# A change to a kernel

A Trainium2 kernel in raw Bass. Each change is traced through the code before it is run; then its result is given, and at the end why.

## The inputs

The reference program's inputs, by name, type and shape:

~~~text
x: float32 [8, 100, 256]
ctx_2048: float32 [8, 1444, 256]
mask_1xSxS2_ff0: float32 [1, 100, 1444]
g_xattn: float32 [2]
g_ffn: float32 [2]
L0_xattn_Wq: float32 [256, 2048]
L0_xattn_bq: float32 [2048]
L0_xattn_Wk: float32 [256, 512]
L0_xattn_bk: float32 [512]
L0_xattn_Wv: float32 [256, 512]
L0_xattn_bv: float32 [512]
L0_xattn_Wo: float32 [2048, 256]
L0_xattn_qn_w: float32 [128]
L0_xattn_kn_w: float32 [128]
L0_ffn_gate_weight: float32 [8, 256]
L0_ffn_wi: float32 [8, 256, 1024]
L0_ffn_wo: float32 [8, 1024, 256]
L1_xattn_Wq: float32 [256, 256]
L1_xattn_bq: float32 [256]
L1_xattn_Wkv: float32 [256, 512]
L1_xattn_bkv: float32 [512]
L1_xattn_Wp: float32 [256, 256]
L1_xattn_bp: float32 [256]
L1_ffn_Wr: float32 [8, 256]
L1_ffn_Wg: float32 [8, 176, 256]
L1_ffn_Wu: float32 [8, 176, 256]
L1_ffn_Wd: float32 [8, 256, 176]
L1_ffn_Wsg: float32 [352, 256]
L1_ffn_Wsu: float32 [352, 256]
L1_ffn_Wsd: float32 [256, 352]
~~~

## The kernel

This version passes the check below. Parts that the changes do not touch are left out, as marked.

~~~python
from contextlib import ExitStack
import numpy as np
import concourse.bass as bass
from concourse import mybir
F32 = mybir.dt.float32
BF16 = mybir.dt.bfloat16
I16 = mybir.dt.int16
I32 = mybir.dt.int32
ALU = mybir.AluOpType
ACT = mybir.ActivationFunctionType
AX = mybir.AxisListType
P = 128
BANK = 512
B = 8
S = 100
T = B * S
NT = -(-T // P)
TR = T - (NT - 1) * P
SE = 1444
D = 256
DC = D // P
LN_EPS = 1e-5
RMS_EPS = 1e-6
HUGE = 3.0e38
ROUND = 12582912.0
class Space:
    def __init__(self, nc, ctx, stage):
        self.nc, self.ctx, self.stage, self.sems = nc, ctx, stage, []
        ctx.callback(self.release)
    def release(self):
        if self.sems:
            self.nc.clear_and_free_semaphores(self.sems)
            self.nc.all_engine_barrier()
    def sb(self, name, shape, dt=F32):
        return self.ctx.enter_context(self.nc.sbuf_tensor(f"{self.stage}_{name}", shape, dt))
    def ps(self, name, shape, dt=F32):
        return self.ctx.enter_context(self.nc.psum_tensor(f"{self.stage}_{name}", shape, dt))
    def sem(self, name):
        self.sems.append(self.nc.alloc_semaphore(f"{self.stage}_{name}"))
        return self.sems[-1]
class Chain:
    def __init__(self, eng, sem, base=0):
        self.eng, self.sem, self.base, self.n = eng, sem, base, 0
    def __call__(self, ins):
        self.n += 1
        ins.then_inc(self.sem, 1)
        self.eng.wait_ge(self.sem, self.base + self.n)
def wait_apart(eng, sem, value, passed):
    eng.wait_ge(sem, value)
    eng.sem_inc(passed, 1)
def token_tiles(ap):
    full = ap[0:(NT - 1) * P, :].rearrange("(n p) d -> p n d", p=P)
    return full, ap[(NT - 1) * P:T, :]
def make_identity(pool, ident, zeroed, done):
    pool.memset(ident[:, :], 0.0).then_inc(zeroed, 1)
    pool.wait_ge(zeroed, 1)
    pool.affine_select(out=ident[:, :], in_=ident[:, :], compare_op=ALU.not_equal, fill=1.0, base=0,
                       pattern=[[-1, P]], channel_multiplier=1).then_inc(done, 1)
def constants(nc, ident, identb, ones):
    with ExitStack() as ctx:
        sp = Space(nc, ctx, "const")
        zeroed, zeroedb, made = sp.sem("zeroed"), sp.sem("zeroedb"), sp.sem("made")
        block = ctx.enter_context(nc.Block())
        @block.gpsimd
        def _(pool):
            make_identity(pool, ident, zeroed, made)
            make_identity(pool, identb, zeroedb, made)
            pool.memset(ones[:, :], 1.0).then_inc(made, 1)
# ... lines 69 to 73 left out
        add = sp.sb("add", [P, NT, D]) if add_src is not None else None
# ... lines 75 to 101 left out
        def _(act):
            if add is not None:
                act.wait_ge(loaded, 16 * n_loads)
                act.activation(g[:, 1:2], g[:, 0:1], ACT.Tanh).then_inc(tanhed, 1)
            if xnT is not None:
                act.wait_ge(var_ready, 1)
                act.activation(stat[:, 2, :], stat[:, 1, :], ACT.Sqrt).then_inc(sqrted, 1)
# ... lines 109 to 155 left out
NH, NKV, HD = 16, 4, 128
KC = -(-SE // P)
KR = SE - (KC - 1) * P
SOFT = float(HD) ** -0.5
def attention0(nc, ident, xnT, ctxT, mask, Wq, bq, Wk, bk, Wv, bv, Wo, qn_w, kn_w, out):
    G = NH // NKV
    parts = [(n * BANK, min(BANK, SE - n * BANK)) for n in range(-(-SE // BANK))]
    NP = len(parts)
    NJ = 8
    NSQ = KC * NKV + NH
    TG = 4
    NG = KC // TG
    rows_of = lambda c: P if c < KC - 1 else KR
    with ExitStack() as ctx:
# ... lines 170 to 183 left out
        KT = sp.sb("KT", [P, NKV, SE])
        V = sp.sb("V", [P, KC, NKV * HD])
        QO = sp.sb("QO", [P, NH, S])
        orow = sp.sb("orow", [S, NH, HD])
        prob = sp.sb("prob", [S, 2, SE])
        PT = sp.sb("PT", [P, NG, TG * S])
# ... lines 190 to 194 left out
        psum = sp.ps("banks", [P, 8, BANK])
        flat = psum[:, :, :].rearrange("p b n -> p (b n)")
        bank = [psum[:, i, :] for i in range(8)]
        SB = [bank[0:3], bank[3:6]]
        score_of = [flat[0:S, 0:SE], flat[0:S, 3 * BANK:3 * BANK + SE]]
        BPT, BO = bank[6], bank[7]
# ... lines 201 to 209 left out
        after = [[(False, c - 2)] if c >= 2 else [] for c in range(KC + 2)]
# ... lines 211 to 213 left out
        NUNIT = len(units)
        N_WEIGHTS = 16 * 10
        block = ctx.enter_context(nc.Block())
        @block.sync
        def _(sync):
# ... lines 219 to 228 left out
            def batch(b):
                sync.wait_ge(kv_ready, 2 * KC * b)
                sync.dma_start(cx[:, :, :], ctxT[:, :, bass.ds(b * SE, SE)].rearrange("c p n -> p c n")).then_inc(ctx_in, 16)
                sync.wait_ge(q_ready, 4 * b)
                sync.dma_start(xb[:, :, :], xnT[:, :, bass.ds(b * S, S)]).then_inc(x_in, 16)
            sync.dma_start(cx[:, :, :], ctxT[:, :, 0:SE].rearrange("c p n -> p c n")).then_inc(ctx_in, 16)
            sync.dma_start(xb[:, :, :], xnT[:, :, 0:S]).then_inc(x_in, 16)
# ... lines 236 to 243 left out
        def _(pool):
            with pool.Fori(0, B) as b:
                for c in range(KC):
                    n = rows_of(c)
                    wait_apart(pool, k_rs, KC * b + c + 1, passed)
                    for g in range(NKV):
                        i = pool.tensor_scalar(krow[0:n, c, g * HD:(g + 1) * HD], krow[0:n, c, g * HD:(g + 1) * HD],
                                               kstat[0:n, 3, c * NKV + g:c * NKV + g + 1], 0.0, ALU.mult, ALU.add)
                    i.then_inc(k_norm, 1)
        @block.tensor
        def _(pe):
            pe.wait_ge(weights, N_WEIGHTS)
            with pe.Fori(0, B) as b:
# ... lines 257 to 263 left out
                def project(c):
                    n = rows_of(c)
                    for j, w in enumerate((wk, wv)):
                        if c < 3:
                            pe.wait_ge(wo_evac, b)
                            pe.wait_ge(q_evac, 4 * b + (1 if c + j == 0 else 4))
                        else:
                            pe.wait_ge(kv_evac, 2 * KC * b + 2 * (c - 3) + j + 1)
                        for k in range(DC):
                            mm = pe.matmul(SB[j][c % 3][0:n, :], cx[:, k, c * P:c * P + n], w[:, k, :],
                                           start=(k == 0), stop=(k == DC - 1))
                        mm.then_inc(kv_ready, 1)
# ... lines 276 to 298 left out
                def scores(h, n):
                    if n == 0 and h >= 2:
                        pe.wait_ge(max_done, NH * b + h - 1)
                    at, w = parts[n]
                    mm = pe.matmul(SB[h % 2][n][0:S, 0:w], QO[:, h, :], KT[:, h // G, at:at + w],
                                   start=True, stop=True)
                    if n == NP - 1:
                        mm.then_inc(s_ready, 1)
                def turn(h, g):
                    if g == 0:
                        pe.wait_ge(exp_done, NH * b + h + 1)
                    pe.wait_ge(pt_evac, NG * NH * b + NG * h + g)
                    for j in range(TG):
                        c = TG * g + j
                        n = rows_of(c)
                        mm = pe.transpose(BPT[0:n, j * S:(j + 1) * S], prob[:, h % 2, c * P:c * P + n],
                                          ident[0:S, 0:S])
                    mm.then_inc(pt_ready, 1)
                def weigh(h, g):
                    if g == 0:
                        pe.wait_ge(o_evac, NH * b + h)
                    pe.wait_ge(pt_evac, NG * NH * b + NG * h + g + 1)
                    for j in range(TG):
                        c = TG * g + j
                        n = rows_of(c)
                        mm = pe.matmul(BO[0:S, 0:HD], PT[0:n, g, j * S:(j + 1) * S],
                                       V[0:n, c, (h // G) * HD:(h // G + 1) * HD],
                                       start=(c == 0), stop=(c == KC - 1))
                    mm.then_inc(pv_done, 1)
# ... lines 328 to 353 left out
        def _(dve):
# ... lines 355 to 359 left out
            with dve.Fori(0, B) as b:
# ... lines 361 to 366 left out
                for c in range(KC + 2):
                    if c >= 2:
                        at = (slice(0, rows_of(c - 2)), slice((c - 2) * NKV, (c - 1) * NKV))
                        dve.wait_ge(k_sd, KC * b + c - 1)
                        dve.reciprocal(kstat[at[0], 3, at[1]], kstat[at[0], 2, at[1]]).then_inc(k_rs, 1)
                    if c < KC:
                        n = rows_of(c)
# ... lines 374 to 393 left out
                    if c == 1:
                        dve.wait_ge(q_sd, b + 1)
                        dve.reciprocal(qstat[:, 3, :], qstat[:, 2, :]).then_inc(q_rs, 1)
                    if 2 <= c < 6:
                        hs = slice(4 * (c - 2), 4 * (c - 1))
                        dve.wait_ge(q_rs, b + 1)
                        dve.tensor_tensor(orow[:, hs, :], orow[:, hs, :],
                                          qstat[:, 3, hs].unsqueeze(2).to_broadcast([S, 4, HD]),
                                          ALU.mult).then_inc(q_norm, 1)
                def maximum(h):
                    wait_apart(dve, s_ready, NH * b + h + 1, passed)
                    if h >= 2:
                        wait_apart(dve, pt_ready, NG * NH * b + NG * (h - 1), passed)
                    dve.tensor_tensor_reduce(prob[:, h % 2, :], score_of[h % 2], maskt[:, :], 1.0, -HUGE,
                                             ALU.add, ALU.max, soft[:, 0, h:h + 1]).then_inc(max_found, 1)
                    dve.wait_ge(max_found, NH * b + h + 1)
                    dve.tensor_scalar(soft[:, 1, h:h + 1], soft[:, 0, h:h + 1], -1.0, None,
                                      ALU.mult).then_inc(max_done, 1)
                maximum(0)
                maximum(1)
                for h in range(NH):
                    dve.wait_ge(pt_ready, NG * NH * b + NG * h + 2)
                    dve.wait_ge(pv_done, NG * NH * b + max(NG * (h - 1) + 2, 0))
                    dve.tensor_copy(PT[:, 1, :], BPT[:, 0:TG * S]).then_inc(pt_evac, 1)
                    dve.wait_ge(exp_done, NH * b + h + 1)
                    dve.reciprocal(soft[:, 3, h:h + 1], soft[:, 2, h:h + 1]).then_inc(sum_turned, 1)
                    dve.wait_ge(pv_done, NG * NH * b + NG * (h + 1))
                    dve.wait_ge(sum_turned, NH * b + h + 1)
# ... lines 422 to 429 left out
        def _(act):
            act.wait_ge(set_up, 1)
            with act.Fori(0, B) as b:
                for h in range(NH):
                    if h % 4 == 0:
                        act.wait_ge(q_evac, 4 * b + h // 4 + 1)
                    act.wait_ge(squared, NSQ * b + max(h - NJ + 1, 0))
                    act.activation(junk[0:S, h % NJ, :], orow[:, h, :], ACT.Square,
                                   accum_out=qstat[:, 0, h:h + 1]).then_inc(squared, 1)
# ... lines 439 to 466 left out
                def exponential(h):
                    act.wait_ge(max_done, NH * b + h + 1)
                    act.activation(prob[:, h % 2, :], prob[:, h % 2, :], ACT.Exp, bias=soft[:, 1, h:h + 1],
                                   accum_out=soft[:, 2, h:h + 1]).then_inc(exp_done, 1)
                exponential(0)
                for h in range(NH):
                    for g in (0, 2):
                        act.wait_ge(pt_ready, NG * NH * b + NG * h + g + 1)
                        act.wait_ge(pv_done, NG * NH * b + max(NG * (h - 1) + g + 1, 0))
                        if g < NG - 1:
                            act.copy(PT[:, g, :], BPT[:, 0:TG * S]).then_inc(pt_evac, 1)
# ... lines 478 to 487 left out
CAP = int(np.floor(1.25 * T / E0))
CAP = max(CAP + CAP % 2, 4)
# ... lines 490 to 513 left out
def moe0(nc, ident, ones, xnT, xrow, gateT, wi, wo, out):
    HC = I0 // P
    W4 = 4 * CAP
    with ExitStack() as ctx:
        sp = Space(nc, ctx, "m0")
        gw = sp.sb("gw", [P, DC, E0])
        before = sp.sb("before", [P, P])
# ... lines 521 to 533 left out
        psum = sp.ps("banks", [P, 8, BANK])
# ... lines 535 to 546 left out
        def _(pool):
            pool.memset(before[:, :], 1.0).then_inc(pool_own, 1)
            pool.iota(slot_no[:, :], [[1, CAP]], 0, 0, allow_small_or_imprecise_dtypes=True).then_inc(set_up, 1)
            pool.iota(index_weight[:, :, :], [[0, NT], [-1, E0]], E0, 0,
                      allow_small_or_imprecise_dtypes=True).then_inc(set_up, 1)
            pool.memset(gate[:, 0], 0.0).then_inc(set_up, 1)
            pool.wait_ge(pool_own, 1)
            pool.affine_select(out=before[:, :], in_=before[:, :], compare_op=ALU.is_gt, fill=0.0, base=0,
                               pattern=[[1, P]], channel_multiplier=-1).then_inc(set_up, 1)
# ... lines 556 to 617 left out
        def _(act):
            act.wait_ge(to_exp, 1)
            act.activation(gate[:, 2], gate[:, 2], ACT.Exp).then_inc(exp_done, 1)
            with act.Fori(0, E0 // 2) as i:
                for j in range(2):
                    if j == 0:
                        act.wait_ge(e_ready, 2 * i)
                    for half in range(2):
                        act.wait_ge(h_ready, 4 * i + 2 * j + half + 1)
                        act.activation(hid[:, j, 4 * half:4 * half + 4, :].rearrange("p c s -> p (c s)"),
                                       bank[half + 2 * j][:, 0:W4], ACT.Gelu).then_inc(gelu_done, 1)
# ... lines 629 to 694 left out
TH = T // 2
def moe1(nc, ident, xnT, WrT, Wgu, Wd, out):
    FN = F1 // FC1
    with ExitStack() as ctx:
# ... lines 699 to 710 left out
        psum = sp.ps("banks", [P, 8, BANK])
# ... lines 712 to 718 left out
        NQ = FN * 2
        block = ctx.enter_context(nc.Block())
        @block.gpsimd
        def _(pool):
            pool.iota(index_weight[:, :, :], [[0, NT], [-1, E1]], E1, 0,
                      allow_small_or_imprecise_dtypes=True).then_inc(set_up, 1)
            pool.memset(gate[:, 0], 0.0).then_inc(set_up, 1)
            pool.memset(weight[:, :, E1:NX1], 1.0).then_inc(set_up, 1)
            pool.memset(acc[:, :, :], 0.0).then_inc(set_up, 1)
# ... lines 728 to 742 left out
        def _(act):
            act.wait_ge(to_exp, 1)
            act.activation(gate[:, 2], gate[:, 2], ACT.Exp).then_inc(exp_done, 1)
            with act.Fori(0, NX1 // 2) as i:
                for j in range(2):
# ... lines 748 to 789 left out
        def _(pe):
# ... lines 791 to 798 left out
            with pe.Fori(0, NX1 // 2) as i:
                for j in range(2):
                    pe.wait_ge(w_in, 64 * i + 32 * (j + 1))
                    for q in range(NQ):
                        c, half = q // 2, q % 2
                        m = NQ * j + q
                        for which, ready in ((0, g_ready), (1, u_ready)):
                            pe.wait_ge(gu_done, 2 * NQ * i + max(m - 1, 0))
                            for k in range(DC):
                                mm = pe.matmul(bank[2 * which + q % 2][0:FC1, 0:TH],
                                               wgu[:, j, k, which, c * FC1:(c + 1) * FC1],
                                               xnT[:, k, half * TH:(half + 1) * TH],
                                               start=(k == 0), stop=(k == DC - 1))
                            mm.then_inc(ready, 1)
                    pe.wait_ge(gu_done, 2 * NQ * i + NQ * (j + 1))
                    for n in range(NT):
                        rows = P if n < NT - 1 else TR
                        pe.wait_ge(o_done, 2 * NT * i + max(NT * j + n - 3, 0))
                        for c in range(FN):
                            mm = pe.matmul(bank[4 + n % 4][0:rows, 0:D], gu[:, c, n * P:n * P + rows],
# ... lines 819 to 822 left out
NR = 4
RK = B * SE // NR
CH = -(-RK // P)
CR = RK - (CH - 1) * P
NM = -(-RK // BANK)
LW = RK - (NM - 1) * BANK
LCH = -(-LW // P)
LN255 = float(np.log(255.0))
QT1 = T // P
NMAIN = H1 * QT1
NLEFT = H1 // 4
NTILE = NMAIN + NLEFT
def kv1(nc, ident, identb, ones, ctxT, Wkv, bkv, k_dram, v_dram, sv_dram):
    NPAIR = (CH + 1) // 2
    assert CH % 2 == 1 and NPAIR == 2 * NM
    shape_of = lambda u: (P, 2) if u < NPAIR - 1 else (CR, 1)
    C = H1 * HD1
    with ExitStack() as ctx:
        sp = Space(nc, ctx, "kv")
        w = sp.sb("w", [P, DC, 2 * C])
        bias = sp.sb("bias", [P, 2 * C])
# ... lines 844 to 869 left out
        width = [BANK] * (NM - 1) + [LW]
        @block.sync
        def _(sync):
            sync.dma_start(w[:, :, :], Wkv.rearrange("(c p) n -> p c n", p=P)).then_inc(w_in, 16)
            sync.dma_start(bias[:, :], bkv.to_broadcast([P, 2 * C])).then_inc(w_in, 16)
            with sync.Fori(0, NR) as r:
                for m in range(NM):
# ... lines 877 to 881 left out
                for m in range(NM):
                    sync.wait_ge(t_evac, NPAIR * r + 2 * (m + 1))
                    for i in range(4):
                        dst = k_dram.rearrange("(q i) (g r) n -> i g r q n", i=4, g=NR)
                        dst = dst[i, bass.ds(r, 1), :, :, m * BANK:m * BANK + width[m]].rearrange(
                            "a r q n -> (a r) q n")
                        sync.dma_start(dst, kT[32 * i:32 * i + 32, m % 2, :, 0:width[m]]).then_inc(stored_k[m % 2], 16)
            sync.wait_ge(sv_done, 1)
            sync.dma_start(sv_dram.rearrange("(c p) a -> p c a", p=P), vcol[:, :, 1:2],
                           allow_slow_non_contiguous=True).then_inc(stored, 16)
            for j in range(NR):
                sync.wait_ge(v_done, j + 1)
# ... lines 894 to 907 left out
            def lower(r, u):
                n, count = shape_of(u)
                kh = khat[0:n, u % 2, 0:count * C].rearrange("p (c h d) -> p c h d", c=count, h=H1)
                pool.wait_ge(hi_done, NPAIR * r + u + 1)
                for c in range(count):
                    i = pool.tensor_tensor(ksplit[0:n, u % 2, c, :, 1, :], kh[:, c], ksplit[0:n, u % 2, c, :, 0, :],
                                           ALU.subtract)
                i.then_inc(split, 1)
# ... lines 916 to 927 left out
        def _(pe):
# ... lines 929 to 931 left out
            with pe.Fori(0, NR) as r:
                def turn(u):
                    n, count = shape_of(u)
                    wait_apart(pe, split, NPAIR * r + u + 1, passed)
                    wait_apart(pe, t_evac, NPAIR * r + max(u - 1, 0), passed)
                    for c in range(count):
                        for q in range(4):
                            mm = pe.transpose(tps[:, u % 2, c, q, 0:n],
                                              ksplit[0:n, u % 2, c, 4 * q:4 * q + 4].rearrange("p h s d -> p (h s d)"),
                                              id16[0:n, 0:n])
                    mm.then_inc(turned, 1)
                for u in range(NPAIR):
                    n, count = shape_of(u)
                    if u % 2 == 0:
                        pe.wait_ge(cx_in[u // 2], 16 * (r + 1))
                    pe.wait_ge(k_evac, NPAIR * r + max(u - 1, 0))
                    pe.wait_ge(v_evac, NPAIR * r + max(u - 1, 0))
                    for c in range(count):
                        at = (2 * u + c) * P
# ... lines 951 to 970 left out
        def _(act):
            def out_of_psum(r, u):
                n, count = shape_of(u)
                m = u // 2
                if u % 2 == 0:
                    act.wait_ge(stored_k[m % 2], 16 * 4 * (NM // 2 * r + m // 2))
                act.wait_ge(turned, NPAIR * r + u + 1)
                at = (u % 2) * 2 * P
                act.copy(kT[:, m % 2, :, at:at + count * n].rearrange("p q (c n) -> p c q n", c=count),
                         tps[:, u % 2, 0:count, :, 0:n]).then_inc(t_evac, 1)
            with act.Fori(0, NR) as r:
                for u in range(NPAIR):
                    n, count = shape_of(u)
                    act.wait_ge(kv_ready, NPAIR * r + u + 1)
                    act.wait_ge(v_added, NPAIR * r + max(u - 1, 0))
                    act.copy(vraw[0:n, u % 2, 0:count, :], vps[0:n, u % 2, 0:count, :]).then_inc(v_evac, 1)
                    act.wait_ge(khat_done, NPAIR * r + u + 1)
                    act.wait_ge(turned, NPAIR * r + max(u - 1, 0))
                    act.copy(ksplit[0:n, u % 2, 0:count, :, 0, :].rearrange("p c h d -> p (c h) d"),
                             khat[0:n, u % 2, 0:count * C].rearrange("p (g d) -> p g d", d=HD1)).then_inc(hi_done, 1)
# ... lines 991 to 995 left out
        def _(dve):
            dve.wait_ge(w_in, 32)
            OWN = 5
            with dve.Fori(0, NR) as r:
                own = Chain(dve, own_, (OWN * NPAIR) * r)
                for u in range(NPAIR):
# ... lines 1002 to 1015 left out
                    own(dve.tensor_scalar(k_, k_, ROUND, ROUND, ALU.add, ALU.subtract))
                    dve.wait_ge(split, NPAIR * r + max(u - 1, 0))
                    dve.tensor_tensor(by_head(kh), by_head(k_),
                                      st[:, 1, 0:H].unsqueeze(2).to_broadcast([n, H, HD1]),
# ... lines 1020 to 1023 left out
            dve.tensor_reduce(vmax[:, :], vrow[:, :, :].rearrange("p c d -> p d c"), AX.X, ALU.max,
                              apply_absolute_value=True).then_inc(vm_ready, 1)
            dve.wait_ge(vt_ready, 1)
            own(dve.tensor_reduce(vcol[:, :, 0], xps[:, 0, 0:C].rearrange("p (k n) -> p k n", k=DC), AX.X, ALU.max))
# ... lines 1028 to 1042 left out
def q1(nc, ident, xnT, Wq, bq, q_dram, nsq_dram, nsql_dram):
    C = H1 * HD1
    scale = float(HD1) ** -0.5
    with ExitStack() as ctx:
        sp = Space(nc, ctx, "q1")
        w = sp.sb("w", [P, DC, C])
        bias = sp.sb("bias", [P, C])
# ... lines 1050 to 1055 left out
        psum = sp.ps("qp", [P, 4, BANK])
# ... lines 1057 to 1064 left out
        def _(sync):
            sync.dma_start(w[:, :, :], Wq.rearrange("(c p) n -> p c n", p=P)).then_inc(w_in, 16)
            sync.dma_start(bias[:, :], bq.to_broadcast([P, C])).then_inc(w_in, 16)
            sync.wait_ge(nsq, 1)
            sync.dma_start(nsq_dram, nsq_t[:, :, :].rearrange("p h n -> p (h n)")).then_inc(stored, 16)
            sync.dma_start(nsql_dram, st[0:TR, 3, NT - 1, :]).then_inc(stored, 16)
            for h in range(H1):
                sync.wait_ge(t_evac, h + 1)
                sync.dma_start(q_dram[h], qT[:, h % 2, :]).then_inc(stored_q[h % 2], 16)
            sync.wait_ge(stored, 32)
            for i in range(2):
                sync.wait_ge(stored_q[i], 16 * H1 // 2)
        @block.gpsimd
        def _(pool):
            pool.tensor_copy(id16[:, :], ident[:, :]).then_inc(id_done, 1)
            pool.memset(q[:, NT - 1, :], 0.0).then_inc(id_done, 1)
# ... lines 1081 to 1096 left out
                    mm = pe.transpose(tps[h % 2][:, n * P:n * P + rows],
                                      qrep[0:rows, n, h].rearrange("p s d -> p (s d)"), id16[0:rows, 0:rows])
                mm.then_inc(turned, 1)
        @block.scalar
        def _(act):
            for h in range(H1):
                act.wait_ge(turned, h + 1)
                if h >= 2:
                    act.wait_ge(stored_q[h % 2], 16 * (h // 2))
                act.copy(qT[:, h % 2, :], tps[h % 2][:, :]).then_inc(t_evac, 1)
        @block.vector
        def _(dve):
            own = Chain(dve, own_)
            dve.wait_ge(w_in, 32)
            dve.wait_ge(id_done, 2)
            for n in range(NT):
                rows = rows_of(n)
                if n % 2 == 0:
                    dve.wait_ge(q_ready, min(n + 2, NT))
                own(dve.tensor_tensor(q[0:rows, n, :], psum[0:rows, n // 2, (n % 2) * C:(n % 2 + 1) * C],
                                      bias[0:rows, :], ALU.add))
            qh = q[:, :, :].rearrange("p n (h d) -> p n h d", h=H1)
            own(dve.tensor_scalar(q[:, :, :], q[:, :, :], scale, None, ALU.mult))
            own(dve.tensor_reduce(st[:, 0], qh, AX.X, ALU.max, apply_absolute_value=True))
            own(dve.tensor_scalar(st[:, 1], st[:, 0], 1.0 / 127.0, 1e-8, ALU.mult, ALU.max))
            own(dve.reciprocal(st[:, 2], st[:, 1]))
            own(dve.tensor_scalar(st[:, 3], st[:, 1], -1.0, None, ALU.mult))
            dve.tensor_copy(nsq_t[:, :, :].rearrange("p h n -> p n h"), st[:, 3, 0:QT1]).then_inc(nsq, 1)
            own(dve.tensor_tensor(qh, qh, st[:, 2].unsqueeze(3).to_broadcast([P, NT, H1, HD1]), ALU.mult))
            own(dve.tensor_scalar(q[:, :, :], q[:, :, :], ROUND, ROUND, ALU.add, ALU.subtract))
            for n in range(NT):
                i = dve.tensor_copy(qrep[:, n], qh[:, n].unsqueeze(2).to_broadcast([P, H1, 8, HD1]))
                own(i)
            dve.nop().then_inc(rep, 1)
            dve.nop().then_inc(own_, 1)
def attention1(nc, ident, q_dram, nsq_dram, nsql_dram, k_dram, v_dram, sv_dram, Wp, bp, out):
    C = H1 * HD1
    width = [BANK] * (NM - 1) + [LW]
    NPL = 3
    AHEAD = 4
    NU = 2 * NM
    NX = NM * NR
    blocks = [(m, g) for m in range(NM) for g in range(NR)]
    assert len(blocks) == 24 and NTILE % 2 == 0
    with ExitStack() as ctx:
        sp = Space(nc, ctx, "a1")
        kb = sp.sb("kb", [P, 2, RK], F16)
        vb = sp.sb("vb", [P, 2, NR * CH, HD1], BF16)
        qb = sp.sb("qb", [P, 2, NR, T], F16)
        kl = sp.sb("kl", [P, 2, 4, RK], F16)
        vl = sp.sb("vl", [P, 2, 4, NR * CH, HD1], BF16)
        ql = sp.sb("ql", [P, NR, H1, TR], F16)
        nsq = sp.sb("nsq", [P, NTILE])
        sq = sp.sb("sq", [P, NTILE])
        svb = sp.sb("svb", [P, C])
        pi = sp.sb("pi", [P, NPL, NR, BANK], I16)
        pb = sp.sb("pb", [P, NPL, NR * BANK], BF16)
        pl = sp.sb("pl", [P, NR, LCH * P], BF16)
        pt = sp.sb("pt", [P, NM, NR * 4, P], BF16)
        mx = sp.sb("mx", [P, 2, NX])
        nb = sp.sb("nb", [P, 2, 2])
        sums = sp.sb("sums", [P, 4, NU])
        osc = sp.sb("osc", [P, 2, 2])
        ao = sp.sb("ao", [P, NT, C])
        aoT = sp.sb("aoT", [P, DC, T])
        wp = sp.sb("wp", [P, DC, D])
        bpb = sp.sb("bpb", [P, D])
        res = sp.sb("res", [P, NT, D])
        psum = sp.ps("banks", [P, 8, BANK])
        OB = 7
        names = ("w_in", "kv_in0", "kv_in1", "kl_in0", "kl_in1", "a_ready", "a_done", "max_found", "osc_done", "sq_done", "pool_own", "b_ready", "exp_done", "bias_done",
                 "conv_done", "pv_part", "o_evac", "own", "set_up", "aot_ready", "aot_evac",
                 "res_ready", "res_done", "stored")
        (w_in, kv_in0, kv_in1, kl_in0, kl_in1, a_ready, a_done, max_found, osc_done, sq_done, pool_own, b_ready, exp_done, bias_done, conv_done, pv_part,
         o_evac, own_, set_up, aot_ready, aot_evac, res_ready, res_done, stored) = (
             sp.sem(n) for n in names)
        passed, q_cleared = sp.sem("passed"), sp.sem("q_cleared")
        N_WEIGHTS, N_HEAD = 8 + NR, 16 * (2 + NR)
        kv_in, kl_in = (kv_in0, kv_in1), (kl_in0, kl_in1)
        pt_in = [sp.sem(f"pt_in{m}") for m in range(NM)]
        block = ctx.enter_context(nc.Block())
        def main_tile(par, qt):
            def operands(m, g):
                return [(qb[:, par, g, qt * P:(qt + 1) * P], kb[:, par, m * BANK:m * BANK + width[m]], slice(0, P))]
            return operands, lambda c: vb[:, par, c, :]
        def left_tile(lt):
            def operands(m, g):
                return [(ql[:, g, 4 * lt + i, :], kl[:, lt % 2, i, m * BANK:m * BANK + width[m]],
                         slice(32 * i, 32 * i + 32)) for i in range(4)]
            return operands, lambda c: vl[:, lt % 2, :, c, :]
        @block.sync
        def _(sync):
            sync.dma_start(nsq[:, 0:NMAIN], nsq_dram).then_inc(w_in, 16)
            for i in range(4):
                sync.dma_start(nsq[32 * i:32 * i + 32, NMAIN:NTILE],
                               nsql_dram.rearrange("t (l i) -> i t l", i=4)[i],
                               allow_slow_non_contiguous=True).then_inc(w_in, 16)
            sync.dma_start(svb[:, :], sv_dram.rearrange("n a -> a n").to_broadcast([P, C])).then_inc(w_in, 16)
            sync.wait_ge(q_cleared, 2)
# ... lines 1196 to 1200 left out
            def head(h, par):
                sync.dma_start(kb[:, par, :], k_dram[h]).then_inc(kv_in[par], 16)
                for g in range(NR):
                    r = slice(32 * g, 32 * g + 32)
                    sync.dma_start(qb[r, par, g, :], q_dram[h, r]).then_inc(kv_in[par], 16)
                sync.dma_start(vb[:, par].rearrange("p c d -> p (c d)"),
                               v_dram[h].rearrange("p c d -> p (c d)")).then_inc(kv_in[par], 16)
            def left_keys(lt):
                sync.dma_start(kl[:, lt % 2], k_dram[4 * lt:4 * lt + 4].rearrange("h p n -> p h n")
                               ).then_inc(kl_in[lt % 2], 16)
            def left_values(lt):
                sync.dma_start(vl[:, lt % 2].rearrange("p h c d -> p h (c d)"),
                               v_dram[4 * lt:4 * lt + 4].rearrange("h p c d -> p h (c d)")).then_inc(kl_in[lt % 2], 16)
            def turns(tile):
                for m in range(NM):
                    wait_apart(sync, conv_done, NPL + NM * tile + m + 1, passed)
                    wait_apart(sync, pv_part, NU * tile + 2 * m + 2, passed)
                    if m < NM - 1:
                        sync.dma_start_transpose(pt[:, m], pb[:, m % NPL, :]).then_inc(pt_in[m], 16)
                    else:
                        sync.dma_start_transpose(pt[:, m, 0:NR * LCH], pl[:, :, :].rearrange("p g n -> p (g n)")
                                                 ).then_inc(pt_in[m], 16)
            def pair(hp, last):
                for par in range(2):
                    for qt in range(QT1):
                        turns(hp * (2 * QT1) + par * QT1 + qt)
                        if qt == 0 and par == 0:
                            head(hp * 2 + 1, 1)
                        if qt == 0 and par == 1 and not last:
                            head(hp * 2 + 2, 0)
# ... lines 1231 to 1250 left out
        def _(pool):
# ... lines 1252 to 1257 left out
            pool.wait_ge(pool_own, 1)
            pool.nop().then_inc(conv_done, NPL)
            with pool.Fori(0, NTILE // 2) as i:
                for j in range(2):
                    tile = 2 * i + j
                    for m in range(NM):
                        wait_apart(pool, exp_done, 2 + NU * tile + 2 * m + 2, passed)
                        before, back = ((3, 1), (4, 1), (2, 1), (0, 0), (1, 0), (5, 1))[m]
                        wait_apart(pool, pt_in[before], 16 * (tile + 2 - back), passed)
                        if m < NM - 1:
                            pool.tensor_scalar(pb[:, m % NPL, :], pi[:, m % NPL].rearrange("p g n -> p (g n)"), 1.0, 0.0,
                                               ALU.mult, ALU.add).then_inc(conv_done, 1)
                        else:
                            pool.tensor_scalar(pl[:, :, 0:LW], pi[:, m % NPL, :, 0:LW], 1.0, 0.0,
                                               ALU.mult, ALU.add).then_inc(conv_done, 1)
        @block.scalar
        def _(act):
            act.nop().then_inc(exp_done, 2)
            act.wait_ge(sq_done, 1)
            with act.Fori(0, NTILE // 4) as i:
                for j in range(4):
                    tile = 4 * i + j
                    act.wait_ge(bias_done, tile + 1)
                    act.wait_ge(o_evac, tile)
                    for n in range(NU):
                        m, g = n // 2, 2 * (n % 2)
                        w = width[m]
                        wait_apart(act, b_ready, NU * tile + n + 1, passed)
                        if n % 2 == 0:
                            wait_apart(act, conv_done, NM * tile + m + 1, passed)
                        act.activation(pi[:, m % NPL, g:g + 2, 0:w], psum[:, 3 + g:5 + g, 0:w], ACT.Exp,
                                       bias=nb[:, j % 2, 1:2], scale=sq[:, bass.ds(tile, 1)],
                                       accum_out=sums[:, j, n:n + 1]).then_inc(exp_done, 1)
        @block.vector
        def _(dve):
            own = Chain(dve, own_)
            dve.nop().then_inc(o_evac, 3)
            dve.wait_ge(w_in, 16 * N_WEIGHTS)
            dve.tensor_scalar(sq[:, :], nsq[:, :], -1.0, None, ALU.mult).then_inc(sq_done, 1)
            def maximum(tile, j, outputs_between=None, first=False):
                for k in range(NX):
                    dve.wait_ge(a_ready, NX * tile + k + 1)
                    dve.tensor_reduce(mx[:, j % 2, k:k + 1], psum[:, k % 3, 0:width[blocks[k][0]]], AX.X,
                                      ALU.max).then_inc(a_done, 1)
                    if k == 5 and outputs_between is not None:
                        outputs(*outputs_between)
                if not first:
                    dve.wait_ge(exp_done, NU * tile - 10)
                dve.wait_ge(a_done, NX * (tile + 1))
                dve.tensor_reduce(nb[:, j % 2, 0:1], mx[:, j % 2, :], AX.X, ALU.max).then_inc(max_found, 1)
                dve.wait_ge(max_found, tile + 1)
                dve.tensor_scalar(nb[:, j % 2, 1:2], nb[:, j % 2, 0:1], nsq[:, tile_col(tile)], LN255,
                                  ALU.mult, ALU.add).then_inc(bias_done, 1)
            def tile_col(tile):
                return slice(tile, tile + 1) if isinstance(tile, int) else bass.ds(tile, 1)
            def outputs(tile, slot, places):
                dve.wait_ge(pv_part, NU * (tile + 2))
                dve.tensor_reduce(osc[:, slot % 2, 0:1], sums[:, slot % 4, :], AX.X, ALU.add).then_inc(osc_done, 1)
                dve.wait_ge(osc_done, 2 * tile + 1)
                dve.reciprocal(osc[:, slot % 2, 1:2], osc[:, slot % 2, 0:1]).then_inc(osc_done, 1)
                dve.wait_ge(osc_done, 2 * tile + 2)
                for rows, cols, dst, scales in places:
                    i = dve.scalar_tensor_tensor(out=dst, in0=psum[rows, OB, cols],
                                                 scalar=osc[rows, slot % 2, 1:2], in1=scales,
                                                 op0=ALU.mult, op1=ALU.mult)
                i.then_inc(o_evac, 1)
            def head_places(h, qt):
                at = slice(h * HD1, (h + 1) * HD1) if isinstance(h, int) else bass.ds(h * HD1, HD1)
                return [(slice(0, P), slice(0, HD1), ao[:, qt, at], svb[:, at])]
            def left_places(lt):
                out_ = []
                for i in range(4):
                    at = slice((4 * lt + i) * HD1, (4 * lt + i + 1) * HD1)
                    rows = slice(32 * i, 32 * i + 32)
                    out_.append((rows, slice(HD1 * i, HD1 * (i + 1)), ao[0:TR, NT - 1, at], svb[rows, at]))
                return out_
            maximum(0, 0, first=True)
            maximum(1, 1, first=True)
            maximum(2, 2)
            with dve.Fori(0, NMAIN // 12 - 1) as i:
                for j in range(12):
                    maximum(12 * i + j + 3, j + 3, (12 * i + j, j, head_places(2 * i + j // 6, j % 6)))
            for t in range(NMAIN - 12, NTILE):
                places = head_places(t // 6, t % 6) if t < NMAIN else left_places(t - NMAIN)
                if t + 3 < NTILE:
                    maximum(t + 3, t + 3, (t, t, places))
                else:
                    outputs(t, t, places)
            for j in range(4):
                c, n0 = j // 2, 4 * (j % 2)
                w = min(4 * P, T - n0 * P)
                dve.wait_ge(aot_ready, j + 1)
                dve.tensor_copy(aoT[:, c, n0 * P:n0 * P + w], psum[:, j, 0:w]).then_inc(aot_evac, 1)
            for n in range(NT):
                rows = P if n < NT - 1 else TR
                dve.wait_ge(res_ready, n + 1)
                dve.tensor_tensor(res[0:rows, n, :], psum[0:rows, 4 + n % 3, 0:D], bpb[0:rows, :],
                                  ALU.add).then_inc(res_done, 1)
        @block.tensor
        def _(pe):
            def a_block(ops, k, tile, first=False):
                if not (first and k < 3):
                    pe.wait_ge(a_done, NX * tile + k - 2)
                for lhsT, rhs, rows in ops(*blocks[k]):
                    mm = pe.matmul(psum[rows, k % 3, 0:width[blocks[k][0]]], lhsT, rhs, start=True, stop=True)
                mm.then_inc(a_ready, 1)
            def b_unit(ops, n, tile):
                pe.wait_ge(exp_done, NU * tile + n + 1)
                m = n // 2
                for g in (2 * (n % 2), 2 * (n % 2) + 1):
                    for lhsT, rhs, rows in ops(m, g):
                        mm = pe.matmul(psum[rows, 3 + g, 0:width[m]], lhsT, rhs, start=True, stop=True)
                mm.then_inc(b_ready, 1)
            def pv_piece(values, cols, k, tile):
                m = k // 2
                if k == 0:
                    pe.wait_ge(o_evac, tile + 2)
                if k % 2 == 0:
                    pe.wait_ge(pt_in[m], 16 * (tile + 1))
                n_ch = 4 if m < NM - 1 else LCH
                for g in (2 * (k % 2), 2 * (k % 2) + 1):
                    for j in range(n_ch):
                        c = 4 * m + j
                        rows = P if c < CH - 1 else CR
                        mm = pe.matmul(psum[:, OB, 0:cols], pt[0:rows, m, n_ch * g + j, :],
                                       values(g * CH + c)[0:rows], start=(k == 0 and g == 0 and j == 0),
                                       stop=(k == NU - 1 and g == NR - 1 and j == n_ch - 1))
                mm.then_inc(pv_part, 1)
            pieces = [[k for k in range(NU) if 2 + k * 10 // 12 == n] for n in range(NU)]
            def body(tile, cur, nxt, later, prev, prev_cols=HD1, done=AHEAD):
                a = [(nxt, k, tile + 1) for k in range(done, len(blocks))] if nxt is not None else []
                a += [(later, k, tile + 2) for k in range(AHEAD)] if later is not None else []
                for n in range(NU):
                    if cur is not None:
                        b_unit(cur[0], n, tile)
                    for ops, k, t in a[len(a) * n // NU:len(a) * (n + 1) // NU]:
                        a_block(ops[0], k, t)
                    for k in pieces[n]:
                        pv_piece(prev[1], prev_cols, k, tile)
# ... lines 1397 to 1437 left out
            body(NTILE, None, None, None, left_tile(NLEFT - 1), 4 * HD1)
            pe.wait_ge(o_evac, 3 + NTILE)
            for j in range(4):
                c, n0 = j // 2, 4 * (j % 2)
# ... lines 1442 to 1455 left out
def build_program(nc, a, out):
    def dram(name, shape, dt=F32):
        return nc.dram_tensor(name, shape, dt, kind="Internal").ap()
# ... lines 1459 to 1465 left out
    with ExitStack() as ctx:
# ... lines 1467 to 1473 left out
        with nc.sbuf_tensor("all_xrow", [P, NT, D], F32) as xrow:
# ... lines 1475 to 1504 left out
def kernel(**inputs):
    import concourse.bacc as bacc
    from concourse.bass_utils import run_bass_kernel_spmd
    arrays = {n: np.ascontiguousarray(v) for n, v in lay_out({k: np.asarray(v) for k, v in inputs.items()}).items()}
    nc = bacc.Bacc("TRN2", target_bir_lowering=False, num_devices=1)
    args = {n: nc.dram_tensor(f"in_{n}", v.shape, mybir.dt.from_np(v.dtype), kind="ExternalInput").ap()
            for n, v in arrays.items()}
    out = nc.dram_tensor("out", (T, D), F32, kind="ExternalOutput").ap()
    build_program(nc, args, out)
    r = run_bass_kernel_spmd(nc, [{f"in_{n}": v for n, v in arrays.items()}], core_ids=[0])
    return r.results[0]["out"].reshape(B, S, D)
~~~

## The check

Each version is built for the chip and then run in the instruction-level simulator with its race detector on. The run must end, and the outputs must be finite and agree with the reference within bounds. A version can fail by a data race, a semaphore race, a deadlock, NaN or inf, wrong values, a read of memory that it has not written, or a refusal by the build. The simulator fills memory that was never written with NaN and refuses most reads of bytes that still belong to an earlier tile. The race detector takes semaphore waits and drains, with what follows from them, as order. Queue order serves between TensorE's matmuls and transposes, except in the row-tile case below; on another engine it does not order a compute instruction's write after an earlier compute instruction's read, whatever the distance. It also counts as data races, when nothing orders them, two engines on one PSUM bank and 32-partition quadrant, reads included; two matmuls from different row tiles of one tiling mode into one bank and quadrant; and two Pool instructions in which different Q7 cores both read or both write the same 16 partitions, the cores being counted from each operand's start partition. A wait on an engine's compute instruction covers its earlier compute instructions. Most reads of SBUF or PSUM bytes last written under another tensor's name are refused, padding included.

## Change 1, to the kernel above

~~~diff
--- before.py
+++ after.py
@@ -1133,7 +1133,7 @@
     C = H1 * HD1
     width = [BANK] * (NM - 1) + [LW]
     NPL = 3
-    AHEAD = 4
+    AHEAD = 6
     NU = 2 * NM
     NX = NM * NR
     blocks = [(m, g) for m in range(NM) for g in range(NR)]
@@ -1294,33 +1294,46 @@
             dve.nop().then_inc(o_evac, 3)
             dve.wait_ge(w_in, 16 * N_WEIGHTS)
             dve.tensor_scalar(sq[:, :], nsq[:, :], -1.0, None, ALU.mult).then_inc(sq_done, 1)
-            def maximum(tile, j, outputs_between=None, first=False):
-                for k in range(NX):
-                    dve.wait_ge(a_ready, NX * tile + k + 1)
-                    dve.tensor_reduce(mx[:, j % 2, k:k + 1], psum[:, k % 3, 0:width[blocks[k][0]]], AX.X,
-                                      ALU.max).then_inc(a_done, 1)
-                    if k == 5 and outputs_between is not None:
-                        outputs(*outputs_between)
-                if not first:
+            def tile_col(tile):
+                return slice(tile, tile + 1) if isinstance(tile, int) else bass.ds(tile, 1)
+            def largest(tile, j, early=False):
+                if not early:
                     dve.wait_ge(exp_done, NU * tile - 10)
                 dve.wait_ge(a_done, NX * (tile + 1))
                 dve.tensor_reduce(nb[:, j % 2, 0:1], mx[:, j % 2, :], AX.X, ALU.max).then_inc(max_found, 1)
+            def bias(tile, j):
                 dve.wait_ge(max_found, tile + 1)
                 dve.tensor_scalar(nb[:, j % 2, 1:2], nb[:, j % 2, 0:1], nsq[:, tile_col(tile)], LN255,
                                   ALU.mult, ALU.add).then_inc(bias_done, 1)
-            def tile_col(tile):
-                return slice(tile, tile + 1) if isinstance(tile, int) else bass.ds(tile, 1)
+            def sum_up(tile, slot):
+                dve.wait_ge(exp_done, NU * tile + NU + 2)
+                dve.tensor_reduce(osc[:, slot % 2, 0:1], sums[:, slot % 4, :], AX.X, ALU.add).then_inc(osc_done, 1)
+            def invert(tile, slot):
+                dve.wait_ge(osc_done, 2 * tile + 1)
+                dve.reciprocal(osc[:, slot % 2, 1:2], osc[:, slot % 2, 0:1]).then_inc(osc_done, 1)
             def outputs(tile, slot, places):
                 dve.wait_ge(pv_part, NU * (tile + 2))
-                dve.tensor_reduce(osc[:, slot % 2, 0:1], sums[:, slot % 4, :], AX.X, ALU.add).then_inc(osc_done, 1)
-                dve.wait_ge(osc_done, 2 * tile + 1)
-                dve.reciprocal(osc[:, slot % 2, 1:2], osc[:, slot % 2, 0:1]).then_inc(osc_done, 1)
                 dve.wait_ge(osc_done, 2 * tile + 2)
                 for rows, cols, dst, scales in places:
                     i = dve.scalar_tensor_tensor(out=dst, in0=psum[rows, OB, cols],
                                                  scalar=osc[rows, slot % 2, 1:2], in1=scales,
                                                  op0=ALU.mult, op1=ALU.mult)
                 i.then_inc(o_evac, 1)
+            def maximum(tile, j, ready=None, bias_of_last=True):
+                for k in range(NX):
+                    dve.wait_ge(a_ready, NX * tile + k + 1)
+                    dve.tensor_reduce(mx[:, j % 2, k:k + 1], psum[:, k % 3, 0:width[blocks[k][0]]], AX.X,
+                                      ALU.max).then_inc(a_done, 1)
+                    if bias_of_last and k == 0:
+                        largest(tile - 1, j - 1, isinstance(tile, int) and tile <= 2)
+                    if bias_of_last and k == 1:
+                        bias(tile - 1, j - 1)
+                    if ready is not None and k == 3:
+                        sum_up(*ready[0:2])
+                    if ready is not None and k == 4:
+                        invert(*ready[0:2])
+                    if ready is not None and k == 7:
+                        outputs(*ready)
             def head_places(h, qt):
                 at = slice(h * HD1, (h + 1) * HD1) if isinstance(h, int) else bass.ds(h * HD1, HD1)
                 return [(slice(0, P), slice(0, HD1), ao[:, qt, at], svb[:, at])]
@@ -1331,18 +1344,23 @@
                     rows = slice(32 * i, 32 * i + 32)
                     out_.append((rows, slice(HD1 * i, HD1 * (i + 1)), ao[0:TR, NT - 1, at], svb[rows, at]))
                 return out_
-            maximum(0, 0, first=True)
-            maximum(1, 1, first=True)
+            maximum(0, 0, bias_of_last=False)
+            maximum(1, 1)
             maximum(2, 2)
             with dve.Fori(0, NMAIN // 12 - 1) as i:
                 for j in range(12):
                     maximum(12 * i + j + 3, j + 3, (12 * i + j, j, head_places(2 * i + j // 6, j % 6)))
             for t in range(NMAIN - 12, NTILE):
-                places = head_places(t // 6, t % 6) if t < NMAIN else left_places(t - NMAIN)
+                ready = (t, t, head_places(t // 6, t % 6) if t < NMAIN else left_places(t - NMAIN))
                 if t + 3 < NTILE:
-                    maximum(t + 3, t + 3, (t, t, places))
-                else:
-                    outputs(t, t, places)
+                    maximum(t + 3, t + 3, ready)
+                    continue
+                if t + 3 == NTILE:
+                    largest(t + 2, t + 2)
+                    bias(t + 2, t + 2)
+                sum_up(t, t)
+                invert(t, t)
+                outputs(*ready)
             for j in range(4):
                 c, n0 = j // 2, 4 * (j % 2)
                 w = min(4 * P, T - n0 * P)
~~~

### Trace

1. Hunks in order.
 - `AHEAD = 6`: the number of blocks of tile t+2 that PE issues inside body(t). It touches PSUM banks 0 to 2, `a_ready` and `a_done`.
 - `maximum` is split. `largest` (mx, nb column 0, `max_found`) and `bias` (nb column 1, `bias_done`) move to k=0 and k=1 of the next tile's `maximum`.
 - `sum_up` and `invert` (sums, osc, `osc_done`) come out of `outputs` and run at k=3 and k=4. `sum_up` waits on `exp_done`, not on `pv_part`.
 - `outputs` (bank 7, ao, `o_evac`) moves from k=5 to k=7.
 - The tail runs `largest`/`bias` of the last tile once, then three plain `sum_up`, `invert`, `outputs`.

2. Are the A banks still safe with AHEAD 6? `pe.wait_ge(a_done, NX * tile + k - 2)` releases block k after the reduce of block k-3. As 24 is a multiple of 3, this also holds across tiles: (t+1,0) waits for (t,21), the last user of bank 0. The bound does not depend on AHEAD.

3. Is mx ordered? `largest(t-1)` runs after reduce (t,0), which writes the other mx slot. It waits `a_done >= NX*t`, which covers all 24 reduces of t-1. Slot (t-1)%2 is next written in maximum(t+1). Before that, `bias(t-1)` waits `max_found >= t`, which covers the read by `largest`.

4. Is nb ordered? For t=2, `largest` waits `exp_done >= 14`: 2 from the nop plus 12 exponentials of tile 0. Those followed `bias_done >= 1`, so the old reads and the old bias write of slot 0 are over. `early` skips the wait only in maximum(1) and maximum(2), for tiles 0 and 1, which have no earlier user. In the loop, tile 12i+j+3 is no int, so the wait stands.

5. Are sums ready without `pv_part`? `sum_up(t)` waits `12t + 14`, which is 2 plus all exponentials through tile t. ScalarE reuses the slot at t+4 after `o_evac >= t+4`, that is, after outputs(t), which waited `osc_done >= 2t+2`. That closes both directions.

6. Is osc ordered? `sum_up(t)` rewrites osc[t%2,0], read by invert(t-2); outputs(t-2) waited for that invert. `invert(t)` rewrites osc[t%2,1], read by outputs(t-2). It waits `osc_done >= 2t+1`, an increment by `sum_up(t)`, which stands after outputs(t-2) on VectorE, and that wait covers the earlier instructions.

7. Can waits form a cycle in a middle trip? In body(T) with both `nxt` and `later`, the list has 18+6=24 blocks, two per n. n=0 issues (T+1,6),(T+1,7). At n=2 come b_unit(T,2), blocks 10 and 11, then pv pieces 0 and 1, since `2 + k * 10 // 12` is 2 for both. b_unit(T,2) needs bias(T), at k=1 of maximum(T+1), whose blocks 0 and 1 came in body(T-1). Piece 0 waits `o_evac >= T+2`, meaning 3 plus T-1 outputs, so outputs(T-2). That is now at k=7 of maximum(T+1), and block 7 was issued at n=0. Block 11 waits for reduce 8, after outputs(T-2), whose pv work ran in body(T-1). No cycle here.

8. First trips: maximum(0) has no `largest`; bias(0) waits for a(1,1). The prologue is left out, but `done=AHEAD` has it supply blocks of tile 1, or a smaller `done` issues them at n=0, ahead of b_unit(0,2). outputs(0) first runs in maximum(3).

9. Last trips depend on the left tiles. `qrep` fills 128 columns as 8 by HD1, so HD1=16. With `DC` transposes covering C=256, H1=16, so NMAIN=96, NLEFT=4, NTILE=100. Left tiles are 96 to 99. `left_tile` reads `kl[:, lt % 2, ...]`, so tiles 96 and 98 share slot 0, and 97 and 99 share slot 1.

10. Can blocks of tile 98 be issued in body(96), as `later`? body(96) runs b_unit of tile 96 for n=0 to 11, and these read the keys of left tile 0 from kl slot 0. Keys of left tile 2 go into the same slot through `left_keys`, so cannot be there until those b_units have ended. Blocks of tile 98 therefore cannot be mixed into body(96): `later` must be None there. Then body(97) must issue all 24 blocks of tile 98, for which the parameter `done` exists, with done=0. The calls themselves are among the omitted lines; this follows from the slot use and the parameter.

11. Run body(97) so: nxt = tile 98, later None, 24 blocks from k=0. n=0: blocks 0, 1. n=1: 2, 3. n=2: b_unit(97,2), blocks 4, 5, then pv piece 0. b_unit(97,2) needs bias(97), at k=1 of maximum(98): block 1 is out, so that passes. Piece 0 executes `pe.wait_ge(o_evac, tile + 2)` = 99, that is, 3 plus outputs 0 to 95. Where is outputs(95)? In maximum(98), `if ready is not None and k == 7: outputs(*ready)`. VectorE must first pass `a_ready >= 24*98 + 8`, and blocks 6 and 7 of tile 98 are issued at n=3, behind piece 0 on the same in-order queue.

12. So PE waits for `o_evac` 99 while VectorE, after reduce (98,5), waits for block 6. Neither can move. In the earlier version outputs(95) ran at k=5; block 5 is issued at n=2 just before piece 0, so it fitted exactly. AHEAD 6 offsets the shift to k=7 only where blocks are issued ahead, not for a body that starts at zero.

13. Does the printed tail save it? For t=95, `maximum(t + 3, t + 3, ready)` is maximum(98) with outputs(95) inside at k=7. There is no earlier path. If the unseen calls supplied blocks of tile 98 between body(96) and body(97), the cycle would vanish, and body(99) and body(100) close: `largest(99)` needs exponentials of 97 and all blocks of 99 are out.

14. Weighing: data order in mx, nb, sums and osc closes at steps 3 to 6. The one fault found is the cycle in body(97), certain on every schedule if that body starts at block 0, as the two-slot kl implies. The residual doubt is the omitted call. Forecast: a deadlock near the left tiles, PE on `o_evac` and VectorE on `a_ready`.

Verdict before the run: it deadlocks (chance of passing: 21 in 100).

### Result

The version deadlocked.

~~~text
DeadlockException: Deadlock detected!
simulate(): machine quiescent with 7 timeline(s) still parked — deadlock:
  Core 0: PE waits for DVE, DVE waits for PE.
  The program has branches, so an instruction said to be still to come may never run.
  Core 0: PE is stuck at I-15329 (EventSemaphore, just before kernel.py:1400): a1_o_evac (Sem116) is 98 and must be >= 99. DVE I-9314 (TensorScalarPtr, kernel.py:1318) would add 1, but comes 3 instructions after I-9309, where DVE is stuck; 4 more instructions would add to it.
  Core 0: DVE is stuck at I-9309 (TensorReduce, kernel.py:1325): a1_a_ready (Sem105) is 2358 and must be >= 2359. PE I-15359 (Matmult, kernel.py:1380) would add 1, but comes 28 instructions after I-15329, where PE is stuck; 41 more instructions would add to it.
  Core 0: PL is stuck at I-6402 (EventSemaphore, just before kernel.py:1268): a1_exp_done (Sem112) is 1169 and must be >= 1170. ACT I-6471 (Activation, kernel.py:1288) adds 1 on each pass of its loop, and ACT is stuck in that loop at I-6585; 47 more instructions would add to it.
  Core 0: SP is stuck at I-6223 (EventSemaphore, just before kernel.py:1219): a1_pv_part (Sem115) is 1164 and must be >= 1166. PE I-15337 (Matmult, kernel.py:1400) would add 1, but comes 8 instructions after I-15329, where PE is stuck; 47 more instructions would add to it.
  ... the rest is left out
~~~

## Trying a fix

Steps 11 and 12 found this. PE at `a1_o_evac` 98, needing 99, is piece 0 of body(97), which wants outputs(95). DVE at `a1_a_ready` 2358, needing 2359 = 24*98 + 7, is maximum(98) before k=6. Tile 99 likely repeats it.

~~~diff
--- before.py
+++ after.py
@@ -1333,5 +1333,5 @@
                     if ready is not None and k == 4:
                         invert(*ready[0:2])
-                    if ready is not None and k == 7:
+                    if ready is not None and k == (5 if isinstance(tile, int) and tile >= NTILE - 2 else 7):
                         outputs(*ready)
             def head_places(h, qt):
~~~

In maximum(98) and maximum(99), `outputs` needs only blocks 0 to 5, issued before piece 0 even when a body starts at block 0. `invert` at k=4 still precedes it, and its `pv_part` counts come from the preceding body. Other tiles keep k=7, and the simulated run got past them. The tail's waits close by count: `exp_done` 1178, 1190, 1202. The risk is a race or left-out call hidden behind the deadlock; success is likely. Chance of passing: 85 in 100.

The patched version passed the check.

The pass shows that the deadlock is gone; the patched version was not run on a chip. The patch cures the fault, because `outputs` now comes before the wait for block 6 and no wait is dropped. It gives up the later place of `outputs`, `k == 7`, in `maximum(98)` and `maximum(99)` alone. That tile 99 needs it rests on left-out calls, as the cause's "likely" says; no run tested it alone.

## Why change 1 failed

The rule comes from the code: each engine runs its stream in order, and two waits that each need the other's later work never end. Before the change `k == 5` protected this place, since `body(97)` issues block 5 just before piece 0.

A chip would hang too: the Trainium skill's page on debugging hangs names an unsatisfiable set of semaphore waits as a cause. No chip run is shown.

The trace in hindsight. Steps 10 to 12 decided it, and they hold.

Step 10, that tile 98 starts at block 0 in `body(97)`, rested on left-out calls; the stop after exactly six of its blocks fits it. Step 9's NTILE of 100 was inferred, and the result supports it: 2400 − 2358 leaves 42 increments, the one named plus 41. Step 8's prologue was open; the simulated run got past it.

Step 13 passes over `body(98)`. By step 9's slots tile 99 shares slot 1 with tile 97, so `outputs(96)` at `k == 7` likely would close the same cycle there, which was not run. The patched version covers tile 99 as well.

To carry over. When work that another engine waits for moves to a later step of a loop, recount at each body, especially those that start with nothing issued ahead, how many blocks the waiting engine has issued before its wait.
